# SBUF reuse: the layer-1 attention's query, score and turned-probability buffers become views of the layer-0 score buffer, and the FFN hidden-state ring goes from four slots to three

A Trainium2 kernel in raw Bass, reviewed for correctness before it was run.

## The reference

~~~python
import numpy as np
import jax
import jax.numpy as jnp
def _softmax(x, axis=-1):
    return jax.nn.softmax(x, axis=axis)
def _gelu(x):
    return jax.nn.gelu(x, approximate=True)
def _silu(x):
    return jax.nn.silu(x)
def _sigmoid(x):
    return jax.nn.sigmoid(x)
def _layernorm(x, axis=-1, eps=1e-05):
    m = jnp.mean(x, axis=axis, keepdims=True)
    v = jnp.var(x, axis=axis, keepdims=True)
    return (x - m) / jnp.sqrt(v + eps)
def _scatter_add(tgt, idx, src, axis=0):
    return tgt.at[idx].add(src)
def _segment_sum(src, seg, n):
    return jax.ops.segment_sum(src, seg, n)
kernel_name = 'mk_xattn_ffn_d2_seqx_r8_e19464'
def setup_inputs(seed: int=0):
    np.random.seed(seed)
    _w = jnp.asarray
    def _rec_inputs():
        import jax
        import jax.numpy as jnp
        _rk = jax.random.key(seed)
        x = 4.136e-05 + 0.9999 * jax.random.normal(jax.random.fold_in(_rk, 1), (2, 512, 128), jnp.float32)
        _lenS = 512 - jax.random.randint(jax.random.fold_in(_rk, 7), (2,), 0, max(1, 512 // 4) + 1, jnp.int32)
        _lenS2 = 32 - jax.random.randint(jax.random.fold_in(_rk, 8), (2,), 0, max(1, 32 // 4) + 1, jnp.int32)
        _ctx_1024P = jax.random.normal(jax.random.fold_in(_rk, 11), (2, 16, 128), jnp.float32)
        _ctx_1024c = jax.random.dirichlet(jax.random.fold_in(_rk, 511), 0.3 * jnp.ones((16,), jnp.float32), (2, 32))
        _ctx_1024t = jnp.einsum('bsk,bkd->bsd', _ctx_1024c, _ctx_1024P)
        _ctx_1024t = _ctx_1024t * jax.lax.rsqrt(jnp.mean(jnp.square(_ctx_1024t)) + 1e-12) * 0.953939
        ctx_1024 = 7.22013e-05 + 1.00017 * (_ctx_1024t + 0.3 * jax.random.normal(jax.random.fold_in(_rk, 611), (2, 32, 128), jnp.float32))
        _validS = jnp.arange(512)[None, :] < _lenS[:, None]
        _validS2 = jnp.arange(32)[None, :] < _lenS2[:, None]
        _causal = jnp.tril(jnp.ones((512, 512), dtype=bool))
        mask_BxS2_bk1 = jnp.broadcast_to(_validS2[:, :], (2, 32))
        mask_BxS2_bk0 = jnp.logical_not(jnp.broadcast_to(_validS2[:, :], (2, 32)))
        return (x, ctx_1024, mask_BxS2_bk1, mask_BxS2_bk0)
    x, ctx_1024, mask_BxS2_bk1, mask_BxS2_bk0 = _rec_inputs()
    def _L0_xattn_setup():
        import jax, jax.numpy as jnp
        import numpy as np
        B, S, T, D, H = (4, 256, 256, 128, 16)
        HD = D // H
        key = jax.random.key(seed)
        ks = jax.random.split(key, 7)
        src = jax.random.normal(ks[0], (B, S, D), dtype=jnp.float32)
        tgt = jax.random.normal(ks[1], (B, T, D), dtype=jnp.float32)
        attention_mask = jax.random.bernoulli(ks[2], 0.9, (B, S))
        scale = 1.0 / np.sqrt(D)
        Wq = jax.random.normal(ks[3], (D, D), dtype=jnp.float32) * scale
        Wk = jax.random.normal(ks[4], (D, D), dtype=jnp.float32) * scale
        Wv = jax.random.normal(ks[5], (D, D), dtype=jnp.float32) * scale
        Wo = jax.random.normal(ks[6], (D, D), dtype=jnp.float32) * scale
        return {'src': src, 'tgt': tgt, 'attention_mask': attention_mask, 'Wq': Wq, 'Wk': Wk, 'Wv': Wv, 'Wo': Wo}
    _L0_xattn_all = _L0_xattn_setup()
    _L0_xattn_in = {k: v for k, v in _L0_xattn_all.items() if k in ('Wq', 'Wk', 'Wv', 'Wo')}
    del _L0_xattn_all
    def _L0_ffn_setup():
        import jax, jax.numpy as jnp
        import numpy as np
        H = 128
        I = 256
        E = 8
        B, S = (2, 128)
        def _swiglu(x, wg, wu, wd):
            return jax.nn.silu(x @ wg) * (x @ wu) @ wd
        key = jax.random.key(seed)
        ks = jax.random.split(key, 8)
        sc_h = 1.0 / np.sqrt(H)
        sc_i = 1.0 / np.sqrt(I)
        return {'hidden_states': jax.random.normal(ks[0], (B, S, H), jnp.float32), 'gate_w': jax.random.normal(ks[1], (H, E), jnp.float32) * sc_h, 'sh_gate': jax.random.normal(ks[2], (H, I), jnp.float32) * sc_h, 'sh_up': jax.random.normal(ks[3], (H, I), jnp.float32) * sc_h, 'sh_down': jax.random.normal(ks[4], (I, H), jnp.float32) * sc_i, 'rt_gate': jax.random.normal(ks[5], (E, H, I), jnp.float32) * sc_h, 'rt_up': jax.random.normal(ks[6], (E, H, I), jnp.float32) * sc_h, 'rt_down': jax.random.normal(ks[7], (E, I, H), jnp.float32) * sc_i}
    _L0_ffn_all = _L0_ffn_setup()
    _L0_ffn_in = {k: v for k, v in _L0_ffn_all.items() if k in ('gate_w', 'sh_gate', 'sh_up', 'sh_down', 'rt_gate', 'rt_up', 'rt_down')}
    del _L0_ffn_all
    def _L1_xattn_setup():
        import jax, jax.numpy as jnp
        import numpy as np
        NUM_HEADS, NUM_KV, HEAD_DIM, WIDTH = (4, 1, 32, 128)
        MASK_FILL = -2.3819763e+38
        def _apply_rope(x, positions, max_wavelength=10000.0):
            d = x.shape[-1]
            freq_exp = 2.0 / d * jnp.arange(d // 2, dtype=jnp.float32)
            timescale = max_wavelength ** freq_exp
            radians = positions[..., None].astype(jnp.float32) / timescale
            radians = radians[..., None, :]
            sin, cos = (jnp.sin(radians), jnp.cos(radians))
            x1, x2 = jnp.split(x, 2, axis=-1)
            out = jnp.concatenate([x1 * cos - x2 * sin, x2 * cos + x1 * sin], axis=-1)
            return out.astype(x.dtype)
        def _rmsnorm(x, scale):
            var = jnp.mean(jnp.square(x.astype(jnp.float32)), axis=-1, keepdims=True)
            normed = x * jax.lax.rsqrt(var + 1e-06)
            return (normed * (1 + scale)).astype(x.dtype)
        key = jax.random.key(seed)
        ks = jax.random.split(key, 7)
        B, T, S = (8, 64, 256)
        return {'x': jax.random.normal(ks[0], (B, T, WIDTH), jnp.float32), 'mem_seq': jax.random.normal(ks[1], (B, S, WIDTH), jnp.float32), 'mem_mask': jax.random.randint(ks[2], (B, S), 0, 2).astype(bool), 'rms_scale': jax.random.normal(ks[3], (WIDTH,), jnp.float32) * 0.02, 'q_w': jax.random.normal(ks[4], (NUM_HEADS, WIDTH, HEAD_DIM), jnp.float32) / np.sqrt(WIDTH), 'kv_w': jax.random.normal(ks[5], (2, NUM_KV, WIDTH, HEAD_DIM), jnp.float32) / np.sqrt(WIDTH), 'out_w': jax.random.normal(ks[6], (NUM_HEADS, HEAD_DIM, WIDTH), jnp.float32) / np.sqrt(NUM_HEADS * HEAD_DIM)}
    _L1_xattn_all = _L1_xattn_setup()
    _L1_xattn_in = {k: v for k, v in _L1_xattn_all.items() if k in ('rms_scale', 'q_w', 'kv_w', 'out_w')}
    del _L1_xattn_all
    def _L1_ffn_setup():
        import jax, jax.numpy as jnp
        import numpy as np
        B, S, D, E, F, TOP_K = (4, 256, 128, 8, 512, 2)
        key = jax.random.key(seed)
        k0, k1, k2, k3 = jax.random.split(key, 4)
        init = lambda k, shape, fan: (jax.random.normal(k, shape, jnp.float32) / np.sqrt(fan)).astype(jnp.float32)
        return {'x': jax.random.normal(k0, (B, S, D), jnp.float32), 'gate_w': init(k1, (D, E), D), 'w1': init(k2, (E, D, F), D), 'b1': jnp.zeros((E, F), jnp.float32), 'w2': init(k3, (E, F, D), F), 'b2': jnp.zeros((E, D), jnp.float32)}
    _L1_ffn_all = _L1_ffn_setup()
    _L1_ffn_in = {k: v for k, v in _L1_ffn_all.items() if k in ('gate_w', 'w1', 'b1', 'w2', 'b2')}
    del _L1_ffn_all
    return {'x': x, 'ctx_1024': ctx_1024, 'mask_BxS2_bk1': mask_BxS2_bk1, 'mask_BxS2_bk0': mask_BxS2_bk0, 'L0_xattn_Wq': _L0_xattn_in['Wq'], 'L0_xattn_Wk': _L0_xattn_in['Wk'], 'L0_xattn_Wv': _L0_xattn_in['Wv'], 'L0_xattn_Wo': _L0_xattn_in['Wo'], 'L0_ffn_gate_w': _L0_ffn_in['gate_w'], 'L0_ffn_sh_gate': _L0_ffn_in['sh_gate'], 'L0_ffn_sh_up': _L0_ffn_in['sh_up'], 'L0_ffn_sh_down': _L0_ffn_in['sh_down'], 'L0_ffn_rt_gate': _L0_ffn_in['rt_gate'], 'L0_ffn_rt_up': _L0_ffn_in['rt_up'], 'L0_ffn_rt_down': _L0_ffn_in['rt_down'], 'L1_xattn_rms_scale': _L1_xattn_in['rms_scale'], 'L1_xattn_q_w': _L1_xattn_in['q_w'], 'L1_xattn_kv_w': _L1_xattn_in['kv_w'], 'L1_xattn_out_w': _L1_xattn_in['out_w'], 'L1_ffn_gate_w': _L1_ffn_in['gate_w'], 'L1_ffn_w1': _L1_ffn_in['w1'], 'L1_ffn_b1': _L1_ffn_in['b1'], 'L1_ffn_w2': _L1_ffn_in['w2'], 'L1_ffn_b2': _L1_ffn_in['b2']}
def reference(x, ctx_1024, mask_BxS2_bk1, mask_BxS2_bk0, L0_xattn_Wq, L0_xattn_Wk, L0_xattn_Wv, L0_xattn_Wo, L0_ffn_gate_w, L0_ffn_sh_gate, L0_ffn_sh_up, L0_ffn_sh_down, L0_ffn_rt_gate, L0_ffn_rt_up, L0_ffn_rt_down, L1_xattn_rms_scale, L1_xattn_q_w, L1_xattn_kv_w, L1_xattn_out_w, L1_ffn_gate_w, L1_ffn_w1, L1_ffn_b1, L1_ffn_w2, L1_ffn_b2):
    import jax
    import jax.numpy as jnp
    def _L0_xattn_ref(src, tgt, attention_mask, Wq, Wk, Wv, Wo):
        import jax, jax.numpy as jnp
        import numpy as np
        B, S, T, D, H = (4, 256, 256, 128, 16)
        HD = D // H
        b, s, d = src.shape
        t = tgt.shape[1]
        q = (tgt @ Wq.T).reshape(b, t, H, HD).transpose(0, 2, 1, 3)
        k = (src @ Wk.T).reshape(b, s, H, HD).transpose(0, 2, 1, 3)
        v = (src @ Wv.T).reshape(b, s, H, HD).transpose(0, 2, 1, 3)
        scores = jnp.einsum('bhtd,bhsd->bhts', q, k) / np.sqrt(HD)
        mask = attention_mask[:, None, None, :]
        scores = jnp.where(mask, scores, -jnp.inf)
        attn = jax.nn.softmax(scores, axis=-1)
        out = jnp.einsum('bhts,bhsd->bhtd', attn, v)
        out = out.transpose(0, 2, 1, 3).reshape(b, t, d)
        return out @ Wo.T
    def _L0_ffn_ref(hidden_states, gate_w, sh_gate, sh_up, sh_down, rt_gate, rt_up, rt_down):
        import jax, jax.numpy as jnp
        import numpy as np
        H = 128
        I = 256
        E = 8
        B, S = (2, 128)
        def _swiglu(x, wg, wu, wd):
            return jax.nn.silu(x @ wg) * (x @ wu) @ wd
        b, s, h = hidden_states.shape
        x = hidden_states.reshape(-1, h)
        logits = x @ gate_w
        top_val = jnp.max(logits, axis=-1, keepdims=True)
        top_id = jnp.argmax(logits, axis=-1)
        score = jax.nn.sigmoid(top_val)
        xs = x * score
        g = jnp.einsum('th,ehi->eti', xs, rt_gate)
        u = jnp.einsum('th,ehi->eti', xs, rt_up)
        act = jax.nn.silu(g) * u
        y = jnp.einsum('eti,eih->eth', act, rt_down)
        onehot = jax.nn.one_hot(top_id, E, dtype=x.dtype)
        routed = jnp.einsum('eth,te->th', y, onehot)
        shared = _swiglu(x, sh_gate, sh_up, sh_down)
        return (shared + routed).reshape(b, s, h)
    def _L1_xattn_ref(x, mem_seq, mem_mask, rms_scale, q_w, kv_w, out_w):
        import jax, jax.numpy as jnp
        import numpy as np
        NUM_HEADS, NUM_KV, HEAD_DIM, WIDTH = (4, 1, 32, 128)
        MASK_FILL = -2.3819763e+38
        def _apply_rope(x, positions, max_wavelength=10000.0):
            d = x.shape[-1]
            freq_exp = 2.0 / d * jnp.arange(d // 2, dtype=jnp.float32)
            timescale = max_wavelength ** freq_exp
            radians = positions[..., None].astype(jnp.float32) / timescale
            radians = radians[..., None, :]
            sin, cos = (jnp.sin(radians), jnp.cos(radians))
            x1, x2 = jnp.split(x, 2, axis=-1)
            out = jnp.concatenate([x1 * cos - x2 * sin, x2 * cos + x1 * sin], axis=-1)
            return out.astype(x.dtype)
        def _rmsnorm(x, scale):
            var = jnp.mean(jnp.square(x.astype(jnp.float32)), axis=-1, keepdims=True)
            normed = x * jax.lax.rsqrt(var + 1e-06)
            return (normed * (1 + scale)).astype(x.dtype)
        B, S, _ = mem_seq.shape
        T = x.shape[1]
        G = NUM_HEADS // NUM_KV
        xn = _rmsnorm(x, rms_scale)
        mn = _rmsnorm(mem_seq, rms_scale)
        q = jnp.einsum('BTD,NDH->BTNH', xn, q_w)
        kv = jnp.einsum('BSD,cKDH->cBSKH', mn, kv_w)
        k, v = (kv[0], kv[1])
        q_pos = jnp.broadcast_to(jnp.arange(S, T + S), (B, T))
        k_pos = jnp.broadcast_to(jnp.arange(S), (B, S))
        q = _apply_rope(q, q_pos) * HEAD_DIM ** (-0.5)
        k = _apply_rope(k, k_pos)
        q = q.reshape(B, T, NUM_KV, G, HEAD_DIM)
        logits = jnp.einsum('BTKGH,BSKH->BKGTS', q, k, preferred_element_type=jnp.float32)
        masked = jnp.where(mem_mask[:, None, None, None, :], logits, MASK_FILL)
        probs = jax.nn.softmax(masked, axis=-1).astype(x.dtype)
        enc = jnp.einsum('BKGTS,BSKH->BTKGH', probs, v).reshape(B, T, NUM_HEADS, HEAD_DIM)
        return jnp.einsum('BTNH,NHD->BTD', enc, out_w)
    def _L1_ffn_ref(x, gate_w, w1, b1, w2, b2):
        import jax, jax.numpy as jnp
        import numpy as np
        B, S, D, E, F, TOP_K = (4, 256, 128, 8, 512, 2)
        b, s, d = x.shape
        e = gate_w.shape[1]
        xf = x.reshape(-1, d)
        t = xf.shape[0]
        logits = xf @ gate_w
        top_w, top_idx = jax.lax.top_k(logits, TOP_K)
        top_w = jax.nn.softmax(top_w.astype(jnp.float32), axis=-1).astype(x.dtype)
        combine = jnp.zeros((t, e), x.dtype).at[jnp.arange(t)[:, None], top_idx].add(top_w)
        h = jax.nn.gelu(jnp.einsum('td,edf->tef', xf, w1) + b1, approximate=False)
        y = jnp.einsum('tef,efd->ted', h, w2) + b2
        out = jnp.einsum('ted,te->td', y, combine)
        return out.reshape(b, s, d)
    x = x + _L0_xattn_ref(ctx_1024, _layernorm(x, axis=-1), mask_BxS2_bk1, L0_xattn_Wq, L0_xattn_Wk, L0_xattn_Wv, L0_xattn_Wo)
    x = x + _L0_ffn_ref(_layernorm(x, axis=-1), L0_ffn_gate_w, L0_ffn_sh_gate, L0_ffn_sh_up, L0_ffn_sh_down, L0_ffn_rt_gate, L0_ffn_rt_up, L0_ffn_rt_down)
    x = x + _L1_xattn_ref(_layernorm(x, axis=-1), ctx_1024, mask_BxS2_bk0, L1_xattn_rms_scale, L1_xattn_q_w, L1_xattn_kv_w, L1_xattn_out_w)
    x = x + _L1_ffn_ref(_layernorm(x, axis=-1), L1_ffn_gate_w, L1_ffn_w1, L1_ffn_b1, L1_ffn_w2, L1_ffn_b2)
    return x
_drawn_inputs = setup_inputs
def setup_inputs(seed=0):
    import zlib
    import numpy as np
    out = dict(_drawn_inputs(seed))
    spreads = {'L1_ffn_b1': (0.0, 0.1), 'L1_ffn_b2': (0.0, 0.1)}
    factors = {}
    for name, (base, spread) in spreads.items():
        noise = np.random.default_rng([zlib.crc32(name.encode()), seed]).standard_normal(out[name].shape)
        drawn = base * np.exp(spread * noise) if base else spread * noise
        out[name] = jnp.asarray(drawn.astype(out[name].dtype))
    for name, factor in factors.items():
        out[name] = (out[name] * factor).astype(out[name].dtype)
    return out
~~~

## The kernel before

This version passed the check below.

Parts that the change does not touch are left out, as marked.

~~~python
from contextlib import ExitStack
import numpy as np
import concourse.bass as bass
from concourse import mybir
ALU = mybir.AluOpType
ACT = mybir.ActivationFunctionType
F32 = mybir.dt.float32
F32R = mybir.dt.float32r
BF16 = mybir.dt.bfloat16
U8 = mybir.dt.uint8
U32 = mybir.dt.uint32
AX_X = mybir.AxisListType.X
P = 128
B, S, D = 2, 512, 128
T = S // P
SC = 32
H0, H1 = 16, 4
HD0, HD1 = D // H0, D // H1
E = 8
I0 = 256
C0 = I0 // P
F1 = 512
C1 = F1 // P
U0 = E + 1
W0C = 2 * I0 + C0 * D
W1C = F1 + C1 * D
RAW = 3
LAG0, LAG1 = 3, 3
EARLY = 5
HB, HR = 4, 4
N0, N1 = U0 * C0, E * C1
LN_EPS, RMS_EPS = 1e-5, 1e-6
MASKED0, MASKED1 = 3.0e38, 2.3819763e38
ATT0 = dict(stats=0, normed=1, turned=3, sub01=4, sub23=6, exp=7, sums=8, pt01=10, pt23=11, add=13, normed2=14,
            turned2=16, route=17)
ATT0_PE = dict(normed=2, scores01=3, scores23=5, probs01=9, probs23=10, out=12, normed2=15, logits=16)
ATT1 = [dict(y=2, add_y=4, normed=5, turned=7, rotate=8, softmax=10, exp=10, sums=11, pt=13, add=14, normed2=15,
             turned2=17, route=18, ct=21, b2c=22),
        dict(y=3, add_y=6, normed=8, turned=11, rotate=13, softmax=16, exp=17, sums=18, pt=21, add=24, normed2=26,
             turned2=29, route=32, ct=35, b2c=37)]
ATT1_PE = [dict(y=3, normed=6, queries=7, scores=9, probs=12, out=13, normed2=16, logits=17, weights=20, bias=21),
           dict(y=5, normed=10, queries=12, scores=15, probs=20, out=23, normed2=28, logits=30, weights=34, bias=36)]
PA_ = dict(ctxT=0, wkT=64, wvT=192, bm0s=320, bm0=336, wq=352, ident=480, woT=608, _end=736)
PA_KEYS = PA_["wq"]
PB_ = dict(qw=0, kw=128, vw=160, ow=192, rms=320, gate0=321, gate1=329, b1=337, bm1=369, bm1s=373,
           cosk=377, sink=409, iota=441, _end=449)
def two_moe_layers(nc, x, pack_a, pack_b, selectors, b2_rows, rope_q, ctx, masks, w0, w1, out):
    with ExitStack() as stack:
        def sb(name, shape, dt=F32):
            return stack.enter_context(nc.sbuf_tensor(name, shape, dt))
        def sem(name):
            return stack.enter_context(nc.semaphore(name))
        bank = [stack.enter_context(nc.psum_tensor(f"bank{i}", [P, 512], F32)) for i in range(8)]
        def tiles(ap):
            return ap.rearrange("p (t d) -> p t d", t=T)
        X = sb("X", [P, B, T, D])
        pa = sb("pa", [P, PA_["_end"]])
        pb = sb("pb", [P, PB_["_end"]])
        b2 = sb("b2", [2 * E, D])
        rope = sb("rope", [P, 2, S])
        ctx_sb = sb("ctx_sb", [B * SC, D])
        mask_u8 = sb("mask_u8", [1, 2, B * SC], U8)
        maskb = sb("maskb", [1, 2, B * SC], BF16)
        ones1 = sb("ones1", [1, P], BF16)
        neg_half = sb("neg_half", [P, T])
        KVbd = sb("KVbd", [P, 2, B, H0, SC])
        Kbd, Vbd = KVbd[:, 0], KVbd[:, 1]
        M0 = sb("M0", [P, B, 512])
        VW0 = sb("VW0", [P, B, 4, D])
        zT = sb("zT", [P, S])
        Sc = sb("Sc", [P, T, H0, SC])
        PT = KVbd[:].rearrange("p k b h s -> p (k b h s)").rearrange("p (t c q) -> p t c q", t=T, c=4)
        mx0 = sb("mx0", [P, T, H0])
        sm0 = sb("sm0", [P, T, H0])
        rs0 = sb("rs0", [P, T, H0])
        csq = sb("csq", [B * SC, D])
        cms = sb("cms", [B * SC, 1])
        cve = sb("cve", [B * SC, 1])
        crs = sb("crs", [B * SC, 1])
        mn = sb("mn", [B * SC, D])
        mnT = sb("mnT", [P, B * SC])
        rms1 = sb("rms1", [P, 1])
        wq1 = sb("wq1", [P, H1, HD1])
        wq1s = sb("wq1s", [P, H1, HD1])
        wk1 = sb("wk1", [P, H1, HD1])
        wk1s = sb("wk1s", [P, H1, HD1])
        wv1 = sb("wv1", [P, H1, HD1])
        kr = sb("kr", [P, 3, B, SC])
        Kbd1 = sb("Kbd1", [P, B, H1, SC])
        Vbd1 = sb("Vbd1", [P, B, H1, SC])
        VW1 = sb("VW1", [P, B, D])
        qr = sb("qr", [P, 2, S])
        S1 = sb("S1", [P, T * H1, SC])
        P1T = sb("P1T", [P, T, P])
        mx1 = sb("mx1", [P, T * H1])
        sm1 = sb("sm1", [P, T * H1])
        rs1 = sb("rs1", [P, T * H1])
        st = sb("st", [P, T, 6])
        mv = sb("mv", [P, T, 2])
        ve = sb("ve", [P, T])
        rstd = sb("rstd", [P, T])
        ZA = sb("ZA", [P, T, D])
        ZF = sb("ZF", [P, B, T, D])
        gates = sb("gates", [P, 2, 2, E], F32R)
        zhi = sb("zhi", [P, B, S], F32R)
        zlo = sb("zlo", [P, B, S], F32R)
        lg = sb("lg", [P, T, E])
        top = sb("top", [P, T, 8])
        ix = sb("ix", [P, T, 8], U32)
        ixf = sb("ixf", [P, T, 2])
        th = sb("th", [P, T])
        df = sb("df", [P, T])
        sc = sb("sc", [P, T, 2])
        oh = sb("oh", [P, T, E])
        oh2 = sb("oh2", [P, T, E])
        ohs = sb("ohs", [P, B, T, E])
        cmb = sb("cmb", [P, T, E])
        c16 = sb("c16", [P, T, 2 * E], F32R)
        cT16 = sb("cT16", [2 * E, B, S], F32R)
        selr = sb("selr", [2 * E, E, P], F32R)
        b2hi = sb("b2hi", [2 * E, D], F32R)
        b2lo = sb("b2lo", [2 * E, D], F32R)
        b2c = sb("b2c", [P, S])
        raw = sb("raw", [P, RAW, W1C])
        whi = sb("whi", [P, E * W1C], F32R)
        wlo = sb("wlo", [P, E * W1C], F32R)
        w0hi, w0lo = (w[:, 0:U0 * W0C].rearrange("p (u c) -> p u c", u=U0) for w in (whi, wlo))
        w1hi, w1lo = (w[:].rearrange("p (e c) -> p e c", e=E) for w in (whi, wlo))
        xm = sb("xm", [P, 2, T, D])
        xmhi = sb("xmhi", [P, 2, S], F32R)
        xmlo = sb("xmlo", [P, 2, S], F32R)
        sg = sb("sg", [P, 2, S])
        h = sb("h", [P, HB, S])
        hhi = sb("hhi", [P, HR, S], F32R)
        hlo = sb("hlo", [P, HR, S], F32R)
        yT = sb("yT", [P, S])
        cbs = sg
        ym = xm[:].rearrange("p k t d -> p k (t d)")
        sel = ym[0:2 * E].rearrange("p a b -> p (a b)")
        acc = sb("acc", [P, S])
        ident = pa[:, PA_["ident"]:PA_["ident"] + P]
        def a_(name, n):
            return pa[:, PA_[name]:PA_[name] + n]
        def b_(name, n):
            return pb[:, PB_[name]:PB_[name] + n]
        def over_rows(ap, n):
            return ap.unsqueeze(1).to_broadcast([ap.shape[0], n, ap.shape[1]])
        def over_cols(ap, n):
            return ap.unsqueeze(2).to_broadcast([ap.shape[0], ap.shape[1], n])
        names = """keys_in pa_in pb_in sel_in b2_in rope_in ctx_in mask_in out_stored
            const_set maskb_set kv0_psum kbd0_set m0_psum m0_set vbd0_set vw0_psum vw0_set
            csq_set cve_set crs_set mn_set mnT_psum mnT_set rms1_set wts1_set kv1_psum kr_parts kr_set kvbd1_set
            vw1_psum vw1_set sel_set b2hi_set b2lo_set
            stats_set aggr_set ve_set rstd_set za_set zf_set x_updated
            zaT_psum zaT_set s_psum mx0_set s_sub s_exp sm0_set rs0_set pT_psum pT_set o_psum
            zfT_psum zhi_set zlo_set gates_hi_set gates_set lg_psum lg_set top_set ix_set ixf_set oh_set th_set sc_set ohs_set
            yT_set yT_psum q_psum q_sin q_set l1_psum mx1_set s1_sub s1_exp sm1_set rs1_set p1_norm p1T_psum
            p1T_set o1_psum df_set sc1_set oh2_set ohw_set cmb_set c16hi_set c16_set cT_psum cT_set b2_psum b2c_set
            w0hi_set w1hi_set w_lo_set xm_set xmT_psum xmhi_set xmlo_set gu_psum silu_set h_set hhi_set hlo_set
            down0_done up_psum gelu_hi_set gelu_set hi1_set lo1_set down1_done cb_psum cbs_set ym_set acc_set
            accT_psum last_psum""".split()
        s = {n: sem(n) for n in names}
        x_in = [sem(f"x_in{g}") for g in range(B)]
        p_norm = [sem(f"p_norm{t}") for t in range(T)]
        w_in = [sem(f"w_in{i}") for i in range(RAW)]
        X_ORDER = [("a", 0), ("a", 1), ("f", 0), ("b", 0), ("f", 1), ("b", 1), ("o", 0), ("o", 1)]
        LN_ORDER = [("a", 0), ("A", 0), ("a", 1), ("A", 1), ("b", 0), ("B", 0), ("b", 1), ("B", 1)]
        def x_count(stage, g):
            return T * (X_ORDER.index((stage, g)) + 1)
        def ln_count(stage, g):
            return LN_ORDER.index((stage, g)) + 1
        def scores_bank(g, t):
            return bank[6 + t % 2 if g else 4 + t]
        def out_tile(g, t):
            return (bank[6] if g else bank[t])[:, t * D:(t + 1) * D]
        def last_bank(t):
            return bank[(6, 7, 5, 1)[t]]
        def r_count(layer, g):
            return layer * B + g + 1
        def gu_after(n):
            return 2 * C0 * ((n // E) * U0 + n % E + 2)
        def w1_free(e):
            units = min(U0, -(-(e + 1) * W1C // W0C))
            return N0 + units * C0
        W1_AT0 = {w1_free(e) - N0 + LAG0 + 1: e for e in range(E) if w1_free(e) - N0 + LAG0 + 1 < N0}
        W1_AT1 = {3 + 2 * k: e for k, e in enumerate(sorted(set(range(E)) - set(W1_AT0.values())))}
        def turns_masked(g, u, c):
            return u + 1 < U0 and c == 0
        def tick(*sides):
            for side in sides:
                next(side, None)
        x_d = x.rearrange("b (p t) d -> b p (t d)", t=T)
        out_d = out.rearrange("b (p t) d -> b p (t d)", t=T)
        block = stack.enter_context(nc.Block())
        @block.sync
        def _(sp):
            sp.dma_start(X[:, 0].rearrange("p t d -> p (t d)"), x_d[0]).then_inc(x_in[0], 16)
            sp.dma_start(pa[:, PA_KEYS:], pack_a[:, PA_KEYS:]).then_inc(s["pa_in"], 16)
            sp.wait_ge(s["pa_in"], 16)
            for w in range(U0 + E):
                if w == 2:
                    sp.dma_start(X[:, 1].rearrange("p t d -> p (t d)"), x_d[1]).then_inc(x_in[1], 16)
                if w >= RAW:
                    sp.wait_ge(s["w_lo_set"], w - RAW + 1)
                if w < U0:
                    sp.dma_start(raw[:, w % RAW, 0:W0C], w0[w]).then_inc(w_in[w % RAW], 16)
                else:
                    sp.dma_start(raw[:, w % RAW, :], w1[w - U0]).then_inc(w_in[w % RAW], 16)
            for g in range(B):
                parts = 1 if g == 0 else 2
                for k in range(parts):
                    n = T // parts
                    sp.wait_ge(s["x_updated"], x_count("o", g) - T + (k + 1) * n)
                    sp.dma_start(out_d[g][:, k * n * D:(k + 1) * n * D],
                                 X[:, g, k * n:(k + 1) * n].rearrange("p t d -> p (t d)")).then_inc(s["out_stored"], 16)
            sp.wait_ge(s["out_stored"], 16 * 3)
        @block.gpsimd
        def _(pool):
            nc.gpsimd.memset(neg_half[:], -0.5)
            nc.gpsimd.memset(ones1[:], 1.0).then_inc(s["const_set"], 1)
            pool.wait_ge(s["const_set"], 1)
            def power(stage, g):
                pool.wait_ge(s["ve_set"], ln_count(stage, g))
                nc.gpsimd.tensor_tensor(rstd[:], ve[:], neg_half[:], ALU.pow).then_inc(s["rstd_set"], 1)
            def context_power():
                pool.wait_ge(s["cve_set"], 1)
                nc.gpsimd.tensor_tensor(crs[:], cve[:], neg_half[0:B * SC, 0:1], ALU.pow).then_inc(s["crs_set"], 1)
            def weights_low(w):
                r = w % RAW
                if w < U0:
                    hi, lo, c = w0hi[:, w], w0lo[:, w], W0C
                    pool.wait_ge(s["w0hi_set"], w + 1)
                else:
                    hi, lo, c = w1hi[:, w - U0], w1lo[:, w - U0], W1C
                    pool.wait_ge(s["w1hi_set"], w - U0 + 1)
                pool.wait_ge(w_in[r], 16 * (w // RAW + 1))
                nc.gpsimd.tensor_tensor(lo, raw[:, r, 0:c], hi.bitcast(F32), ALU.subtract).then_inc(s["w_lo_set"], 1)
            def normalise0(g, t):
                pool.wait_ge(s["rs0_set"], g * T + t + 1)
                nc.gpsimd.tensor_tensor(Sc[:, t], Sc[:, t],
                                        over_cols(rs0[:, t], SC), ALU.mult).then_inc(p_norm[t], 1)
            def attention0(g):
                at = ATT0
                for k in range(max(at.values()) + 1):
                    if k == at["stats"]:
                        power("a", g)
                    if k == at["sums"]:
                        if g == 0:
                            weights_low(0)
                            weights_low(1)
                        for t in range(T if g else T - 1):
                            normalise0(g, t)
                        if g == 0:
                            context_power()
                            weights_low(2)
                    if k == at["add"]:
                        power("A", g)
                    yield
            def attention1(g):
                at = ATT1[g]
                for k in range(max(at.values()) + 1):
                    if k == at["add_y"]:
                        power("b", g)
                    if k == at["rotate"]:
                        pool.wait_ge(s["q_sin"], g + 1)
                        nc.gpsimd.tensor_tensor(qr[:, 0], qr[:, 0], qr[:, 1], ALU.add).then_inc(s["q_set"], 1)
                    if k == at["add"]:
                        power("B", g)
                    yield
            def mask_x(n):
                g, e = divmod(n, E)
                if n == 0:
                    pool.wait_ge(s["sel_set"], 1)
                pool.wait_ge(s["ohs_set"], g + 1)
                if n >= 2:
                    pool.wait_ge(s["xmT_psum"], n - 1)
                nc.gpsimd.tensor_tensor(xm[:, n % 2], ZF[:, g], over_cols(ohs[:, g, :, e], D),
                                        ALU.mult).then_inc(s["xm_set"], 1)
            def add_y(n):
                g, e = divmod(n, E)
                pool.wait_ge(s["ym_set"], n + 1)
                if e == 0:
                    pool.wait_ge(s["b2c_set"], g + 1)
                    if g:
                        pool.wait_ge(s["accT_psum"], g)
                else:
                    pool.wait_ge(s["acc_set"], n)
                nc.gpsimd.tensor_tensor(acc[:], ym[:, n % 2], b2c[:] if e == 0 else acc[:],
                                        ALU.add).then_inc(s["acc_set"], 1)
            for _ in attention0(0):
                pass
            for w in range(3, EARLY):
                weights_low(w)
            mask_x(0)
# ... lines 295 to 315 left out
        def _(act):
# ... lines 317 to 325 left out
            def attention0(g):
                at = ATT0
                for k in range(max(at.values()) + 1):
# ... lines 329 to 336 left out
                    if k == at["exp"]:
                        for t in range(T):
# ... lines 339 to 341 left out
                            act.wait_ge(s["s_sub"], g * T + t + 1)
                            nc.scalar.activation(Sc[:, t], Sc[:, t], ACT.Exp).then_inc(s["s_exp"], 1)
                        if g:
                            nc.scalar.preload_act_table(ACT.Silu)
# ... lines 346 to 369 left out
            def attention1(g):
                at = ATT1[g]
                for k in range(max(at.values()) + 1):
# ... lines 373 to 384 left out
                    if k == at["exp"]:
                        act.wait_ge(s["s1_sub"], g + 1)
                        nc.scalar.activation(S1[:], S1[:], ACT.Exp).then_inc(s["s1_exp"], 1)
                        nc.scalar.preload_act_table(ACT.Gelu if g else ACT.Silu)
                    if k == at["pt"]:
                        act.wait_ge(s["p1T_psum"], g + 1)
                        if g:
                            act.wait_ge(s["o1_psum"], g)
                        copy(P1T[:], tiles(bank[7][:])).then_inc(s["p1T_set"], 1)
                    if k == at["turned2"]:
                        act.wait_ge(s["zfT_psum"], r_count(1, g))
# ... lines 396 to 414 left out
            def hidden_high(i):
                act.wait_ge(s["h_set"], i + 1)
                if i >= HR:
                    act.wait_ge(s["down0_done"], i - HR + 1)
                copy(hhi[:, i % HR], h[:, i % HB]).then_inc(s["hhi_set"], 1)
            def weights1_high(e):
                w = U0 + e
# ... lines 422 to 468 left out
            for g in range(B):
                for e in range(E):
                    for c in range(C1):
                        j = g * N1 + e * C1 + c
                        tick(*beside[1 + g:])
                        act.wait_ge(s["up_psum"], j + 1)
                        if j >= HB:
                            act.wait_ge(s["lo1_set"], j - HB + 1)
                        else:
                            act.wait_ge(s["hlo_set"], B * N0 - HB + j + 1)
                        bias = pb[:, PB_["b1"] + e * C1 + c:PB_["b1"] + e * C1 + c + 1]
                        nc.scalar.activation(h[:, j % HB], bank[j % 3][:], ACT.Gelu, bias=bias).then_inc(s["gelu_set"], 1)
                        if j % 2:
                            if j >= HR:
                                act.wait_ge(s["down1_done"], j - HR + 1)
                            else:
                                act.wait_ge(s["down0_done"], B * N0 - HR + j + 1)
                            nc.scalar.activation(hhi[:, j % HR], bank[j % 3][:], ACT.Gelu,
                                                 bias=bias).then_inc(s["gelu_hi_set"], 1)
                        if c == 0 and g * E + e:
# ... lines 489 to 493 left out
        def _(dve):
# ... lines 495 to 537 left out
            def setup1_weights():
# ... lines 539 to 551 left out
                dve.wait_ge(s["rms1_set"], 1)
                q4 = b_("qw", P).rearrange("p (h d) -> p h d", h=H1)
                half = HD1 // 2
                v.tensor_scalar(wq1[:], q4, rms1[:], None, ALU.mult)
                v.tensor_scalar(wq1s[:, :, 0:half], q4[:, :, half:HD1], rms1[:], None, ALU.mult)
                v.tensor_scalar(wq1s[:, :, half:HD1], q4[:, :, 0:half], rms1[:], None, ALU.mult)
                kw = b_("kw", HD1)
                v.tensor_scalar(wk1[:], over_rows(kw, H1), rms1[:], None, ALU.mult)
                v.tensor_scalar(wk1s[:, :, 0:half], over_rows(kw[:, half:HD1], H1), rms1[:], None, ALU.mult)
                v.tensor_scalar(wk1s[:, :, half:HD1], over_rows(kw[:, 0:half], H1), rms1[:], None, ALU.mult)
                v.tensor_scalar(wv1[:], over_rows(b_("vw", HD1), H1), rms1[:], None,
                                ALU.mult).then_inc(s["wts1_set"], 1)
            def setup1_keys():
# ... lines 565 to 570 left out
                for b in range(B):
                    v.tensor_tensor(Vbd1[:, b], over_rows(kv[:, 2, b], H1), over_cols(b_("bm1", H1), SC), ALU.mult)
                dve.wait_ge(s["kr_set"], 1)
                for b in range(B):
                    last = v.tensor_tensor(Kbd1[:, b], over_rows(kr[:, 2, b], H1), over_cols(b_("bm1s", H1), SC),
                                           ALU.mult)
                last.then_inc(s["kvbd1_set"], 1)
# ... lines 578 to 602 left out
            def less_maximum0(g, t):
# ... lines 604 to 608 left out
                if g:
                    dve.wait_ge(s["pT_psum"], (g - 1) * T + t + 1)
                v.tensor_tensor(Sc[:, t], scores, over_cols(mx0[:, t], SC), ALU.subtract).then_inc(s["s_sub"], 1)
            def sums0(g, t):
                n = g * T + t
                dve.wait_ge(s["s_exp"], n + 1)
                v.reduce_sum(sm0[:, t], Sc[:, t], AX_X).then_inc(s["sm0_set"], 1)
                dve.wait_ge(s["sm0_set"], n + 1)
                if g:
                    dve.wait_ge(p_norm[t], g)
                v.reciprocal(rs0[:, t], sm0[:, t]).then_inc(s["rs0_set"], 1)
            def attention0(g):
                at = ATT0
                for k in range(max(at.values()) + 1):
# ... lines 623 to 642 left out
                    if k == at["sums"]:
                        for t in range(0 if g else 2, T):
                            sums0(g, t)
                        if g == 0:
                            dve.wait_ge(s["rs0_set"], T)
                            v.tensor_tensor(Sc[:, T - 1], Sc[:, T - 1], over_cols(rs0[:, T - 1], SC),
                                            ALU.mult).then_inc(p_norm[T - 1], 1)
                            setup1_weights()
# ... lines 651 to 674 left out
            def attention1(g):
                at = ATT1[g]
                for k in range(max(at.values()) + 1):
# ... lines 678 to 685 left out
                    if k == at["rotate"]:
                        dve.wait_ge(s["q_psum"], 2 * g + 1)
                        dve.wait_ge(s["rope_in"], 16)
                        if g:
                            dve.wait_ge(s["l1_psum"], g)
                        v.tensor_tensor(qr[:, 0], bank[6][:], rope[:, 0], ALU.mult)
                        dve.wait_ge(s["q_psum"], 2 * g + 2)
                        v.tensor_tensor(qr[:, 1], bank[7][:], rope[:, 1], ALU.mult).then_inc(s["q_sin"], 1)
                    if k == at["softmax"]:
                        dve.wait_ge(s["l1_psum"], g + 1)
# ... lines 696 to 698 left out
                        if g:
                            dve.wait_ge(s["p1T_psum"], g)
                        v.tensor_tensor(S1[:], logits, over_cols(mx1[:], SC), ALU.subtract).then_inc(s["s1_sub"], 1)
                    if k == at["sums"]:
                        dve.wait_ge(s["s1_exp"], g + 1)
                        v.reduce_sum(sm1[:], S1[:], AX_X).then_inc(s["sm1_set"], 1)
                        dve.wait_ge(s["sm1_set"], g + 1)
                        v.reciprocal(rs1[:], sm1[:]).then_inc(s["rs1_set"], 1)
                        dve.wait_ge(s["rs1_set"], g + 1)
                        v.tensor_tensor(S1[:], S1[:], over_cols(rs1[:], SC), ALU.mult).then_inc(s["p1_norm"], 1)
                    if k == at["add"]:
                        dve.wait_ge(s["o1_psum"], g + 1)
# ... lines 711 to 751 left out
            def hidden_low(i):
                dve.wait_ge(s["hhi_set"], i + 1)
                if i >= HR:
                    dve.wait_ge(s["down0_done"], i - HR + 1)
                v.tensor_tensor(hlo[:, i % HR], h[:, i % HB], hhi[:, i % HR].bitcast(F32),
                                ALU.subtract).then_inc(s["hlo_set"], 1)
            for _ in attention0(0):
# ... lines 759 to 763 left out
            for g in range(B):
                for u in range(U0):
                    for c in range(C0):
# ... lines 767 to 769 left out
                        dve.wait_ge(s["gu_psum"], 2 * i + 2)
                        if i >= HB:
                            dve.wait_ge(s["hhi_set"], i - HB + 1)
                            dve.wait_ge(s["hlo_set"], i - HB + 1)
                        v.tensor_tensor(h[:, i % HB], sg[:, i % 2], bank[2 * (i % 2) + 1][:],
                                        ALU.mult).then_inc(s["h_set"], 1)
                        if turns_masked(g, u, c):
# ... lines 777 to 786 left out
            for g in range(B):
                for e in range(E):
                    for c in range(C1):
                        j = g * N1 + e * C1 + c
                        tick(*beside[1 + g:])
                        dve.wait_ge(s["gelu_set"], j + 1)
                        if j >= HR:
                            dve.wait_ge(s["down1_done"], j - HR + 1)
                        else:
                            dve.wait_ge(s["down0_done"], B * N0 - HR + j + 1)
                        if j % 2:
                            dve.wait_ge(s["gelu_hi_set"], j // 2 + 1)
                        else:
                            v.tensor_copy(hhi[:, j % HR], h[:, j % HB]).then_inc(s["hi1_set"], 1)
                            dve.wait_ge(s["hi1_set"], j // 2 + 1)
                        v.tensor_tensor(hlo[:, j % HR], h[:, j % HB], hhi[:, j % HR].bitcast(F32),
                                        ALU.subtract).then_inc(s["lo1_set"], 1)
                        if c == LAG1 and g * E + e:
# ... lines 805 to 811 left out
        def _(pe):
# ... lines 813 to 834 left out
            def transpose_probs0(g, t):
# ... lines 836 to 840 left out
                for c in range(4):
                    last = tr(scores_bank(g, t)[:, c * P:(c + 1) * P], Sc[:, t, 4 * c:4 * c + 4].rearrange("p h s -> p (h s)"), ident)
                last.then_inc(s["pT_psum"], 1)
            def output0(g, t):
# ... lines 845 to 943 left out
            def attention1(g):
                at = ATT1_PE[g]
                for k in range(max(at.values()) + 1):
# ... lines 947 to 964 left out
                    if k == at["scores"]:
                        pe.wait_ge(s["q_set"], g + 1)
                        for t in range(T):
                            o = bank[6][:, t * P:(t + 1) * P]
                            mm(o, qr[:, 0, t * P:(t + 1) * P], Kbd1[:, g].rearrange("p h s -> p (h s)"), start=True,
                               stop=False)
                            last = mm(o, ones1[:], over_rows(maskb[:, 1, g * SC:(g + 1) * SC], H1), start=False,
                                      stop=True)
                        last.then_inc(s["l1_psum"], 1)
                    if k == at["probs"]:
                        pe.wait_ge(s["p1_norm"], g + 1)
                        for t in range(T):
                            last = tr(bank[7][:, t * P:(t + 1) * P],
                                      S1[:, t * H1:(t + 1) * H1].rearrange("p h s -> p (h s)"), ident)
                        last.then_inc(s["p1T_psum"], 1)
                    if k == at["out"]:
                        pe.wait_ge(s["p1T_set"], g + 1)
                        for t in range(T):
                            last = mm(bank[6][:, t * D:(t + 1) * D], P1T[:, t], VW1[:, g], start=True, stop=True)
                        last.then_inc(s["o1_psum"], 1)
                    if k == at["normed2"]:
# ... lines 986 to 1034 left out
            def down0(i):
# ... lines 1036 to 1040 left out
                o = 2 * I0 + c * D
                product(bank[4][:], w0hi[:, u, o:o + D], w0lo[:, u, o:o + D], hhi[:, i % HR], hlo[:, i % HR],
                        r == 0, r == N0 - 1).then_inc(s["down0_done"], 1)
            def down1(j):
# ... lines 1045 to 1052 left out
                e = n % E
                product(bank[3 + n % 2][:], w1hi[:, e, o:o + D], w1lo[:, e, o:o + D], hhi[:, j % HR], hlo[:, j % HR],
                        c == 0, c == C1 - 1).then_inc(s["down1_done"], 1)
            pe.wait_ge(s["const_set"], 1)
# ... lines 1057 to 1118 left out
def kernel(**inputs):
# ... lines 1120 to 1124 left out
    bm0 = (o[:, None] // HD0 == np.arange(H0)[None, :]).astype(f32)
    bm1 = (o[:, None] // HD1 == np.arange(H1)[None, :]).astype(f32)
    half = HD1 // 2
    timescale = (10000.0 ** (2.0 / HD1 * np.arange(half))).astype(f32)
# ... lines 1129 to 1142 left out
    pack_a = cols([ctx.T, a["L0_xattn_Wk"].T, a["L0_xattn_Wv"].T, bm0 * f32(HD0 ** -0.5), bm0, a["L0_xattn_Wq"],
                   np.eye(P, dtype=f32), a["L0_xattn_Wo"].T], PA_)
    qw = a["L1_xattn_q_w"].transpose(1, 0, 2).reshape(D, H1 * HD1)
    kvw = a["L1_xattn_kv_w"][:, 0]
    pack_b = cols([qw, kvw[0], kvw[1], a["L1_xattn_out_w"].reshape(H1 * HD1, D), a["L1_xattn_rms_scale"][:, None],
                   a["L0_ffn_gate_w"], a["L1_ffn_gate_w"], a["L1_ffn_b1"].reshape(E, C1, P).transpose(2, 0, 1), bm1,
                   bm1 * f32(HD1 ** -0.5), cosk, sink, np.tile(np.arange(E, dtype=f32), (P, 1))], PB_)
# ... lines 1150 to 1162 left out
    for name, v in dict(x=a["x"], pack_a=pack_a, pack_b=pack_b, selectors=selectors, b2_rows=b2_rows, rope_q=rope_q, ctx=ctx, masks=masks,
# ... lines 1164 to 1166 left out
        args.append(nc.dram_tensor(f"in_{name}", v.shape, mybir.dt.from_np(v.dtype), kind="ExternalInput").ap())
    out = nc.dram_tensor("out_0", (B, S, D), F32, kind="ExternalOutput").ap()
# ... lines 1169 to 1172 left out
~~~

## The change

The change lowers SBUF use without altering the schedule. The layer-0 score buffer `Sc` is idle once batch 1's probabilities have been transposed, so the layer-1 buffers `qr`, `S1` and `P1T` become disjoint views of it. The hidden ring `h` shrinks to three slots. Its waits are already written in terms of `HB`, so they follow the new depth.

~~~diff
--- before.py
+++ after.py
@@ -26,9 +26,9 @@
 W1C = F1 + C1 * D
 RAW = 3
 LAG0, LAG1 = 3, 3
 EARLY = 5
-HB, HR = 4, 4
+HB, HR = 3, 4
 N0, N1 = U0 * C0, E * C1
 LN_EPS, RMS_EPS = 1e-5, 1e-6
 MASKED0, MASKED1 = 3.0e38, 2.3819763e38
 ATT0 = dict(stats=0, normed=1, turned=3, sub01=4, sub23=6, exp=7, sums=8, pt01=10, pt23=11, add=13, normed2=14,
@@ -88,11 +88,12 @@
         kr = sb("kr", [P, 3, B, SC])
         Kbd1 = sb("Kbd1", [P, B, H1, SC])
         Vbd1 = sb("Vbd1", [P, B, H1, SC])
         VW1 = sb("VW1", [P, B, D])
-        qr = sb("qr", [P, 2, S])
-        S1 = sb("S1", [P, T * H1, SC])
-        P1T = sb("P1T", [P, T, P])
+        later = Sc[:].rearrange("p t h s -> p (t h s)")
+        qr = later[:, 0:2 * S].rearrange("p (k s) -> p k s", k=2)
+        S1 = later[:, 2 * S:3 * S].rearrange("p (n s) -> p n s", s=SC)
+        P1T = later[:, 3 * S:4 * S].rearrange("p (t q) -> p t q", t=T)
         mx1 = sb("mx1", [P, T * H1])
         sm1 = sb("sm1", [P, T * H1])
         rs1 = sb("rs1", [P, T * H1])
         st = sb("st", [P, T, 6])
~~~

## The check

The check is the build for the chip, then a run in the instruction-level simulator with its race detector on. The run must end, and the outputs must be finite and agree with the reference within bounds. The ways it can end:

A. it passes
B. a data race: two accesses to the same memory (SBUF, PSUM or DRAM) that nothing orders, a PSUM bank conflict among them
C. a semaphore race: a wait that different increments can meet, or an increment or clear that is not ordered with a wait and can change what the wait sees
D. deadlock or hang: instructions wait on each other for ever, whether the build finds the cycle, the simulator stops, or the run times out
E. NaN or inf turns up in an output or on the way
F. wrong values: finite, but they differ from the reference by more than the check allows
G. a read of memory that was never written or still holds another tile's data, or an access out of bounds
H. the build refuses the kernel: no space, an operand or instruction that the hardware rules do not allow, or a check of the builder such as low-precision accumulation
I. the chip stops the program with an error

## The review, before the run

**Layout of the views.** `Sc` is [P, 4, 16, 32], or 2048 fp32 per partition.
- `qr` takes 0:1024, which is `Sc` t=0 and t=1.
- `S1` takes 1024:1536 (t=2). It needs T·H1·SC = 4·4·32 = 512.
- `P1T` takes 1536:2048 (t=3). It needs 4·128 = 512.

The three are disjoint, all fp32, and keep their old shapes. The indexing forms used on them (`S1[:]`, `qr[:, 0, a:b]`, `.rearrange`) are the kind already used on other views such as `ym` and `w0hi`.

**Old accesses to `Sc`.** The last user is `attention0(1)`. DVE subtracts, ACT takes Exp, DVE sums, Pool normalises (`p_norm[t]`), and PE transposes (`pT_psum`). Its steps run to k=17, so 18 ticks fit the N0 = 18 iterations of layer 0, batch 0. `attention1(0)` needs that batch's FFN result (`X_ORDER` puts ("f",0) before ("b",0)), so it comes later on every engine.

**`qr` over t=0,1.** The first writer is DVE at `rotate`, after `dve.wait_ge(s["q_psum"], 2 * g + 1)`. PE raises `q_psum` with query matmuls issued after the four groups of batch-1 transposes. The Trainium skill's "TensorE: Matmul & The Clock Gate" states that matmuls finish in program order, so those reads are over. PE follows Pool's normalisation, which follows DVE's sums and ACT's Exp, so the wait covers all of them transitively. Pool's in-place add waits for `q_sin`.

**`S1` over t=2.** DVE writes it after `l1_psum`, a still later PE increment. ACT's Exp waits for `s1_sub`, and PE's transpose waits for `p1_norm`. Safe.

**`P1T` over t=3.** ACT copies after `p1T_psum`, again raised by PE after its old transposes of t=3. Safe.

**Batch 1 of layer 1.** The existing guards on `l1_psum`, `p1T_psum` and `o1_psum` still cover reuse of the three views. Nothing visible writes `Sc` as layer-0 scores after that point.

**`h` ring in layer 0, HB = 3.** `h(i)` waits for `hhi_set` and `hlo_set` at i−2, meaning both readers of unit i−3 are finished. That is the previous holder of slot i%3.

**Layer boundary.** B·N0 = 36 and 36 % 3 = 0, so layer 1's slot j%3 was last used by unit 33+j. For j = 0, 1, 2 the wait `B * N0 - HB + j + 1` gives 34, 35, 36, exactly those units. `hlo_set` also implies ACT's high copy, because DVE waited for `hhi_set` first. `hhi` and `hlo` keep HR = 4, and 36 % 4 = 0.

**`h` ring in layer 1.** `gelu(j)` waits for `lo1_set` ≥ j−2, so DVE's low part of j−3 is done. DVE's even-j high copy precedes that subtraction. Odd j takes its high part from PSUM. `j` runs on over both batches, so the slots stay consistent.

**Deadlock.** The aliases add no waits.
- In layer 1, `gelu(j)` now needs DVE's iteration j−3 instead of j−4. The low part of j−3 needs `gelu(j−3)` and `down1(j−7)`. In the ATT1 tables the handoffs shown (rotate, scores, softmax, exp, probs, pt, out) never step back a tick, so none makes DVE at j−3 need ACT after `gelu(j)`.
- In layer 0, DVE must itself issue `hidden_low(i−3)` before `h(i)`. That call site is not shown. A lag of one or two units works. A lag of three, issued after `h(i)`, would stall DVE on its own semaphore. PE's LAG0 = 3 suits a lag of one, because `gu(i+3)` already needs `h(i+1)`.

This unseen lag deserves the least trust.

**Numerics, space, initialisation.** Arithmetic is unchanged and SBUF use falls by 10 KiB per partition. Every view is written before it is read.

A 89%, B 4%, C 0.5%, D 4%, E 0.5%, F 0.5%, G 0.5%, H 0.5%, I 0.5%

Forecast: A

## The result

The version passed the check.

## An earlier try

An earlier version of this change failed with a data race:

~~~text
RaceCondition: Single-core race (core 0)
READ(hhi) without proper synchronization with prior op WRITE(hhi) which is DVE instruction #291, but this READ is only synchronized with DVE instructions through #290.
Prior Instruction I-1677 : DVE TensorCopy wait:S[down0_done]>=32 out=[dt.float32r@hhi_set:[[2560, 128], [1, 512]]] in=[dt.float32@h_set:[[2048, 128], [1, 512]]]  update:S[hi1_set]++1
Current Instruction I-2950 :  PE Matmult wait:S[hlo_set]>=36 out=[dt.float32@bank4_set:[[512, 128], [1, 512]]] in=[dt.float32r@hhi_set:[[2560, 128], [1, 512]], dt.float32r@whi_set+6784:[[8192, 128], [1, 128]]] start_tensor_calc=False stop_tensor_calc=False tile_size=(128, 128) tile_position=(0, 0) 
~~~

From that version to this one:

~~~diff
--- before.py
+++ after.py
@@ -19,21 +19,21 @@
 E = 8
 I0 = 256
 C0 = I0 // P
 F1 = 512
 C1 = F1 // P
 U0 = E + 1
 W0C = 2 * I0 + C0 * D
 W1C = F1 + C1 * D
 RAW = 3
-LAG0, LAG1 = 4, 3
+LAG0, LAG1 = 3, 3
 EARLY = 5
-HB, HR = 4, 5
+HB, HR = 3, 4
 N0, N1 = U0 * C0, E * C1
 LN_EPS, RMS_EPS = 1e-5, 1e-6
 MASKED0, MASKED1 = 3.0e38, 2.3819763e38
 ATT0 = dict(stats=0, normed=1, turned=3, sub01=4, sub23=6, exp=7, sums=8, pt01=10, pt23=11, add=13, normed2=14,
             turned2=16, route=17)
 ATT0_PE = dict(normed=2, scores01=3, scores23=5, probs01=9, probs23=10, out=12, normed2=15, logits=16)
 ATT1 = [dict(y=2, add_y=4, normed=5, turned=7, rotate=8, softmax=10, exp=10, sums=11, pt=13, add=14, normed2=15,
              turned2=17, route=18, ct=21, b2c=22),
         dict(y=3, add_y=6, normed=8, turned=11, rotate=13, softmax=16, exp=17, sums=18, pt=21, add=24, normed2=26,
@@ -83,21 +83,22 @@
         wq1 = sb("wq1", [P, H1, HD1])
         wq1s = sb("wq1s", [P, H1, HD1])
         wk1 = sb("wk1", [P, H1, HD1])
         wk1s = sb("wk1s", [P, H1, HD1])
         wv1 = sb("wv1", [P, H1, HD1])
         kr = sb("kr", [P, 3, B, SC])
         Kbd1 = sb("Kbd1", [P, B, H1, SC])
         Vbd1 = sb("Vbd1", [P, B, H1, SC])
         VW1 = sb("VW1", [P, B, D])
-        qr = sb("qr", [P, 2, S])
-        S1 = sb("S1", [P, T * H1, SC])
-        P1T = sb("P1T", [P, T, P])
+        later = Sc[:].rearrange("p t h s -> p (t h s)")
+        qr = later[:, 0:2 * S].rearrange("p (k s) -> p k s", k=2)
+        S1 = later[:, 2 * S:3 * S].rearrange("p (n s) -> p n s", s=SC)
+        P1T = later[:, 3 * S:4 * S].rearrange("p (t q) -> p t q", t=T)
         mx1 = sb("mx1", [P, T * H1])
         sm1 = sb("sm1", [P, T * H1])
         rs1 = sb("rs1", [P, T * H1])
         st = sb("st", [P, T, 6])
         mv = sb("mv", [P, T, 2])
         ve = sb("ve", [P, T])
         rstd = sb("rstd", [P, T])
         ZA = sb("ZA", [P, T, D])
         ZF = sb("ZF", [P, B, T, D])
~~~

## Which parts matter

Each of these was run through the same check:

- the change without its part at lines 30 to 30 (from `HB, HR = 4, 4`) of the kernel before: passed the check
- the change without its part at lines 92 to 94 (from `qr = sb("qr", [P, 2, S])`) of the kernel before: passed the check

## Why

**Layer boundary of the hidden rings.** Each ring is indexed by the unit number modulo its depth. The layer-0 counter `i` runs to B·N0 = 2·18 = 36, then `j` starts again at 0. The guards assume the residues carry on without a break: `dve.wait_ge(s["down0_done"], B * N0 - HR + j + 1)` for `hhi` and `hlo`, and `act.wait_ge(s["hlo_set"], B * N0 - HB + j + 1)` for `h`. They are exact only when the depth divides 36. Here 36 % 3 = 0 and 36 % 4 = 0. For `h`, j = 0, 1, 2 wait for 34, 35, 36, which retire units 33, 34, 35, the last holders of slots 0, 1, 2.

**The earlier try** shows the slip. With `HB, HR = 4, 5`, 36 % 5 = 1. The prior instruction waits for `S[down0_done]>=32`, and 36 − 5 + j + 1 = 32 gives j = 0, which writes `hhi` slot 0. Slot 0 was last used by unit 35, since 35 % 5 = 0. The PE read confirms that unit. `hlo_set>=36` is unit 35, and `whi_set+6784` is 8·768 + 512 + 128, the last expert (u = 8) with c = 1. The count of 32 retires only units 0 to 31, so DVE could overwrite the slot while `down0` still needed it. With depth 5 only j = 0 was short. For j = 1 to 4 the holder is unit 30 + j, and the wait of 32 + j covers it. The present HR = 4 is also that of the version before.

**Ring `h` within a layer.** In layer 0, `h(i)` waits for `hhi_set` and `hlo_set` at i − 2, so both readers of unit i − 3 are done. In layer 1, `gelu(j)` waits for `lo1_set` at j − 2. DVE is the only reader of `h` there, and an even trip's `tensor_copy` precedes its subtract. DVE raises `hlo_set` itself, so `hidden_low(i - 3)` must be issued before `h(i)`. The call site is left out. The finished run shows that three slots are enough.

**Views over `Sc`.** The ranges 0:1024, 1024:1536 and 1536:2048 are disjoint and fill the buffer exactly. Their first writers wait for PE: `qr` for `q_psum`, `S1` for `l1_psum`, `P1T` for `p1T_psum`. PE raises these after it has transposed batch 1's layer-0 probabilities out of `Sc`. Those transposes come after Exp, the sums and the normalisation, so one PE count covers every older access. Had `qr`'s writer waited, neither there nor earlier in its own stream, for any PE count raised after the old transposes of t = 0 and 1, nor for any count of another engine raised after such a wait, nothing would have ordered its write after those reads (not run).

**Batch 1 of layer 1.** The views keep the guards that the separate buffers had: `l1_psum` before `qr`, `p1T_psum` before `S1`, `o1_psum` before `P1T`.

**The two parts.** Each passes with the other left out, so neither depends on the other. The saving is 8 KiB per partition from the views and 2 KiB from `h`.

**Not settled.** The earlier try differs from this version in LAG0, HB, HR and the views together. The race names `hhi`, whose depth is HR. LAG0 was never varied alone, and HB values other than 3 and 4 were not run. PE's full order and its wait ahead of the transposes in `transpose_probs0` are in lines left out, so for these the pass is the evidence.

## On a chip

The first write into each view rests on PE's counts also covering its earlier transposes; the Trainium skill's "TensorE: Matmul & The Clock Gate" supports this by stating that matmuls start and complete in program order. Real engine timing, and whether the smaller footprint or shallower ring changes speed, rest on nothing shown.

## The review in hindsight

The forecast of A was right. The deciding step was the modulus check at the layer boundary: "B·N0 = 36 and 36 % 3 = 0", followed by "`hhi` and `hlo` keep HR = 4, and 36 % 4 = 0". That is the condition the earlier try broke with HR = 5, and the review reached it by counting alone.

The review also tied the first write into each view to a later PE increment, which is what the aliasing rests on. It put its least trust in the layer-0 lag of `hidden_low`, whose call site is left out, and named the lag that would stall DVE on its own semaphore. The run ended, so that doubt is closed by the result and not by a visible line.

One step was thinner than it sounded. "PE follows Pool's normalisation" depends on a wait ahead of the transposes in `transpose_probs0` that is left out, and the review did not mark it as assumed.

## What to carry to other kernels

When a ring's depth changes and two phases share the ring with separate trip counters, check that the first phase's total is a multiple of the depth, or rewrite the boundary wait for the true last holder of each slot. In the earlier try 36 units over five slots left exactly one slot under-guarded, and that was a race. When a buffer becomes a view of an older one, find for each view the first writer's wait and check that every engine's last access to the old contents, not just that of the engine raising it, is complete before the increment that meets the wait.
